# A change to a kernel

A Trainium2 kernel in raw Bass. Each change is traced through the code before it is run; then its result is given, and at the end why.

## The inputs

The reference program's inputs, by name, type and shape:

~~~text
x: float32 [2, 2048, 512]
ctx_1024: float32 [2, 128, 512]
mask_1xSxS2_ff0: float32 [1, 2048, 128]
L0_xattn_kernel_q: float32 [1, 1, 512, 512]
L0_xattn_kernel_k: float32 [1, 1, 512, 512]
L0_xattn_kernel_v: float32 [1, 1, 512, 512]
L0_xattn_bias_q: float32 [512]
L0_xattn_bias_k: float32 [512]
L0_xattn_bias_v: float32 [512]
L0_ffn_weight: float32 [512, 512]
L0_ffn_bias: float32 [512]
L1_xattn_W: float32 [512, 1024]
L1_xattn_b: float32 [512]
L1_ffn_Wg: float32 [512, 16]
L1_ffn_bg: float32 [16]
L1_ffn_w1: float32 [16, 512, 512]
L1_ffn_b1: float32 [16, 1]
L1_ffn_w2: float32 [16, 512, 512]
L1_ffn_b2: float32 [16, 1]
L1_ffn_w3: float32 [16, 512, 512]
L1_ffn_b3: float32 [16, 1]
~~~

## The kernel

This version passes the check below. Parts that the changes do not touch are left out, as marked.

~~~python
from collections import namedtuple
from contextlib import ExitStack
import numpy as np
import concourse.bass as bass
from concourse import mybir
F32 = mybir.dt.float32
F32R = mybir.dt.float32r
FP8 = mybir.dt.float8e4
U32 = mybir.dt.uint32
ALU = mybir.AluOpType
ACT = mybir.ActivationFunctionType
AX_X = mybir.AxisListType.X
P = 128
QBLK = 32
FP6_MAX = 7.5
FP6_TO_FP8 = 64.0
SCALE_FLOOR = 1e-30
LN_EPS = 1e-5
LOWEST = -3.0e38
def build(nc, io):
    B, S, D = io.x.shape
    KEYS = io.mask_t.shape[0]
    E = io.wg.shape[1]
    TOP = P
    C = D // P
    GRP = 4
    GT = GRP * P
    N = B * S // P
    G = N // GRP
    GB = G // B
    NB = D // QBLK
    SEG = G * E
    ROWS = B * E
    CB = B * KEYS
    assert D == 512 and KEYS == P and SEG == P and C == GRP and S % GT == 0
    ctx = ExitStack()
    sem_names = """
# ... lines 38 to 43 left out
        k_top k_cand k_self k_exp k_tr k_out k_pos a_soft
        a_w d_w g_w p_w p_tok a_thi d_tlo a_h d_hhi d_hlo g_hlo p_h p_y d_y
    """.split()
    sm = namedtuple("Semaphores", sem_names)(*[ctx.enter_context(nc.semaphore(n)) for n in sem_names])
    XR = 10
    RAW = 3
    WR = 5
    sem_x = [ctx.enter_context(nc.semaphore(f"x_in{i}")) for i in range(XR)]
    sem_mask = [ctx.enter_context(nc.semaphore(f"mask_in{i}")) for i in range(2)]
    sem_seg = [ctx.enter_context(nc.semaphore(f"logits_out{i}")) for i in range(2)]
    sem_bn = [ctx.enter_context(nc.semaphore(f"sums{i}")) for i in range(4)]
    sem_x3 = [ctx.enter_context(nc.semaphore(f"x3_out{i}")) for i in range(2)]
    sem_xn4 = [ctx.enter_context(nc.semaphore(f"xn4_out{i}")) for i in range(2)]
    sem_raw = [ctx.enter_context(nc.semaphore(f"raw_in{i}")) for i in range(RAW)]
    sem_tok = [[ctx.enter_context(nc.semaphore(f"tok_in{i}{b}")) for b in range(B)] for i in range(2)]
    sem_add = [ctx.enter_context(nc.semaphore(f"added{b}")) for b in range(B)]
    top = [-(-nc.sbuf_base // 64) * 64]
    def place(name, shape, dt=F32, at=None):
        size = int(np.prod(shape[1:])) * mybir.dt.size(dt)
        off = top[0] if at is None else at
        if at is None:
            top[0] = off + -(-size // 32) * 32
        return nc.alloc_sbuf_tensor_at(name, shape, dt, offset=off)
# ... lines 67 to 92 left out
    phase_base = top[0]
    wq_h, wq_l = place("wq_h", [P, C, D], F32R), place("wq_l", [P, C, D], F32R)
    at_wf = top[0]
    wf_h, wf_l = place("wf_h", [P, C, D], F32R), place("wf_l", [P, C, D], F32R)
# ... lines 97 to 127 left out
    KB = 1024
# ... lines 129 to 138 left out
    wv_h = place("wv_h", [P, C, D], F32R, at=at_wf)
    wv_l = place("wv_l", [P, C, D], F32R, at=at_wf + 8 * KB)
    wf8 = place("ffn_w_fp8", [P, C * D], FP8, at=at_lt)
    wstat = [place(f"ffn_w_stat{i}", [P, C * NB], at=at_seg + 256 * i) for i in range(3)]
    cmean = place("ctx_mean", [P, C * B], at=at_seg + KB)
    top[0] = phase_base
    left = [place(f"left{i}", [P, GT]) for i in range(3)]
    exps = place("exps", [P, GT])
    pos = place("pos", [P, TOP], U32)
    pack = place("pack", [P, 2 * TOP + 1])
    negm = place("negm", [P, 1])
    cand = place("cand", [ROWS, GB, 2 * TOP + 1])
    lv = [place(f"list_v{i}", [ROWS, 2 * TOP]) for i in range(2)]
    li = [place(f"list_i{i}", [ROWS, 2 * TOP]) for i in range(2)]
    ge = place("ge", [ROWS, TOP * 2])
    dif = place("dif", [ROWS, TOP * 2])
    top_v, top_i = place("top_v", [ROWS, TOP]), place("top_i", [ROWS, TOP])
    gmax = place("gmax", [ROWS, 4])
    eg = place("eg", [ROWS, GB])
    es = place("es", [ROWS, GB])
    w_raw = [place(f"w_raw{i}", [P, C, D]) for i in range(RAW)]
    w_h = [place(f"w_h{i}", [P, C, D], F32R) for i in range(WR)]
    w_l = [place(f"w_l{i}", [P, C, D], F32R) for i in range(WR)]
    tok = [place(f"tok{i}", [P, B, D]) for i in range(2)]
    tok_h, tok_l = place("tokT_h", [P, C, B * P], F32R), place("tokT_l", [P, C, B * P], F32R)
    h32 = [place(f"h32_{i}", [P, 2 * B * P]) for i in range(2)]
    h_h = [place(f"hT_h{i}", [P, C, B * P], F32R) for i in range(2)]
    h_l = [place(f"hT_l{i}", [P, C, B * P], F32R) for i in range(2)]
    y = [[place(f"y{i}{b}", [P, D]) for b in range(B)] for i in range(2)]
    assert top[0] <= nc.sbuf_usable_end, (top[0], nc.sbuf_usable_end)
    def banks(*names):
        return [ctx.enter_context(nc.psum_tensor(n, [P, GT], F32)) for n in names]
    ps = banks(*[f"bank{i}" for i in range(8)])
    ps_ta, ps_tb, ps_q, ps_av, ps_f, ps_c, ps_s = ps[0], ps[1], ps[2:4], ps[4], ps[5], ps[6], ps[7]
    ps_wf = (ps_ta, ps_av, ps_f, ps_c)
    ps_tok, ps_hid, ps_y = ps[0:2], ps[2:6], ps[6:8]
    def chunked(w):
        return w.rearrange("(c p) n -> p c n", p=P)
    def rows_on_all(v, n):
        return v.rearrange("(a n) -> a n", a=1).to_broadcast([P, n])
    def link(eng, ins, sem, chain):
        chain[0] += 1
        ins.then_inc(sem, 1)
        eng.wait_ge(sem, chain[0])
    def three_passes(pe, out, pairs):
        last = None
        n = 0
        for a_h, a_l, b_h, b_l in pairs:
            for a, b in ((a_h, b_h), (a_h, b_l), (a_l, b_h)):
                last = pe.matmul(out, a, b, start=(n == 0), stop=(n == 3 * len(pairs) - 1))
                n += 1
        return last
    def four_transposes(pe, bank, src):
        for c in range(C):
            last = pe.transpose(bank[:, c * P:(c + 1) * P], src[:, c * P:(c + 1) * P], ident[:, :])
        return last
    def blocks(t):
        return t.rearrange("p (n k) -> p n k", k=QBLK)
    def spread(s, n):
        return s.unsqueeze(2).to_broadcast([P, n, QBLK])
    def in4(bank):
        return bank[:, :].rearrange("p (c t) -> p c t", c=C)
    def batch(k):
        return k // (N // B)
    def cols(j):
        return slice((j % GRP) * P, (j % GRP + 1) * P)
    LAST = N + 3
    def valid(j):
        return 0 <= j < N
    def q_units(k):
        n = k + GRP + 1
        return (n // GRP, n % GRP, n) if 0 <= n < N else None
    def scores_of(k):
        g = (k + 1) // GRP
        return g if (k + 1) % GRP == 0 and 0 <= g < G else None
    def logits_of(k):
        g = (k - 6) // GRP
        return g if (k - 6) % GRP == 0 and 0 <= g < G else None
    def counts(order):
        at = {what: n + 1 for n, what in enumerate(order.split())}
        at["all"] = len(order.split())
        return at
    A = counts("wq ctx wk wv k k wc2 cm wf wf wf wf wc1")
    V = counts("wq ctx wk wg mean k k wf8 v v wf wf wf wf cm wc2 bias bias")
    T = counts("k k v v wf wf wf wf mix mix")
    GS = counts("half wv wf wc1")
    order = [(0, 0), (0, 1)]
    for e in range(1, E):
        order += [(e, 0), (e - 1, 2), (e, 1)]
    order += [(E - 1, 2)]
    when = {w: i for i, w in enumerate(order)}
    on_pool = [i < 4 or i % 3 == 2 for i in range(len(order))]
    lo_count = [sum(1 for n in range(i + 1) if on_pool[n] == on_pool[i]) for i in range(len(order))]
    AHEAD = 3
    def lo_done(eng, i):
        eng.wait_ge(sm.g_w if on_pool[i] else sm.d_w, lo_count[i])
    def phase1_over(eng):
        eng.wait_ge(sm.p_c, N)
        eng.wait_ge(sm.p_l, G)
        eng.wait_ge(sm.d_x3, N)
        eng.wait_ge(sm.a_l, G)
        for s in range(2):
            eng.wait_ge(sem_x3[s], 16 * (N // 2))
            eng.wait_ge(sem_xn4[s], 16 * (N // 2))
            eng.wait_ge(sem_seg[s], 16 * (G // 2))
    def setup_over(eng):
        eng.wait_ge(sm.a_set, A["all"])
        eng.wait_ge(sm.d_set, V["all"])
        eng.wait_ge(sm.p_set, T["all"])
    def w1_split(eng):
        eng.wait_ge(sm.g_set, GS["all"])
    def used(eng, i):
        e, layer = order[i]
        if layer == 2:
            eng.wait_ge(sm.p_y, B * (e + 1))
        else:
            eng.wait_ge(sm.p_h, 4 * e + 2 * layer + 2)
    block = ctx.enter_context(nc.Block())
    @block.sync
    def _(sp):
        def load_x(j):
            if j >= XR:
                sp.wait_ge(sm.d_x1, j - XR + 1)
            sp.dma_start(x_in[j % XR][:, :], x_tiles[j]).then_inc(sem_x[j % XR], 16)
        def load_mask(g):
            if g >= 2:
                sp.wait_ge(sm.d_s, g - 1)
            s = (g % GB) * GT
            sp.dma_start(mask[g % 2][:, :], io.mask_t[:, s:s + GT]).then_inc(sem_mask[g % 2], 16)
        x_tiles = io.x.rearrange("b (n p) d -> (b n) p d", p=P)
        out_tiles = io.out.rearrange("b (n p) d -> (b n) p d", p=P)
        xn4_tiles = io.xn4.rearrange("(n p) d -> n p d", p=P)
        load_x(0)
        sp.dma_start(ident[:, :], io.ident).then_inc(sm.c_ident, 16)
        load_x(1)
        sp.dma_start(stage[0][:, :, :], chunked(io.wq)).then_inc(sm.c_wq, 16)
        sp.dma_start(ctx_raw[:, :, :], chunked(io.ctx_t)).then_inc(sm.c_ctx, 16)
        load_x(2)
        sp.dma_start(stage[1][:, :, :], chunked(io.wk)).then_inc(sm.c_wk, 16)
        sp.dma_start(bq[:, :], io.bq).then_inc(sm.c_misc, 16)
        sp.dma_start(bk[:, :], io.bk).then_inc(sm.c_misc, 16)
        sp.dma_start(wg_raw[:, :, :], chunked(io.wg)).then_inc(sm.c_misc, 16)
        load_x(3)
        load_x(4)
        sp.dma_start(stage[2][:, :, :], chunked(io.wv)).then_inc(sm.c_wv, 16)
        sp.dma_start(vbias[:, :], rows_on_all(io.bv, D)).then_inc(sm.c_vbias, 16)
        load_x(5)
        sp.dma_start(stage[3][:, :, :], chunked(io.wf)).then_inc(sm.c_wf, 16)
        load_x(6)
        load_x(7)
        load_mask(0)
        sp.wait_ge(sm.a_set, A["wq"])
        sp.wait_ge(sm.d_set, V["wq"])
        sp.dma_start(stage[0][:, :, :], chunked(io.wc_t[0:D, :])).then_inc(sm.c_wc1, 16)
        sp.wait_ge(sm.a_set, A["wk"])
        sp.wait_ge(sm.d_set, V["wk"])
        sp.dma_start(stage[1][:, :, :], chunked(io.wc_t[D:2 * D, :])).then_inc(sm.c_wc2, 16)
        load_x(8)
        load_x(9)
        load_mask(1)
        sp.dma_start(bg[:, :], io.bg).then_inc(sm.c_late, 16)
        sp.dma_start(segbase[:, :], io.segbase).then_inc(sm.c_late, 16)
        sp.dma_start(fbias[:, :], rows_on_all(io.bf, D)).then_inc(sm.c_late, 16)
        for b in range(B):
            sp.dma_start(cbias[:, b, :], rows_on_all(io.bc, D)).then_inc(sm.c_late, 16)
        for dst, src in ((b1, io.b1), (b2, io.b2), (b3, io.b3)):
            sp.dma_start(dst[:, :], rows_on_all(src, E)).then_inc(sm.c_late, 16)
        for k in range(0, LAST + 1):
            if k + XR < N:
                load_x(k + XR)
            g = k // GRP
            if k % GRP == 0 and 1 < g + 1 < G:
                load_mask(g + 1)
            j = k - 3
            if valid(j):
                sp.wait_ge(sm.d_x3, j + 1)
                sp.dma_start(out_tiles[j], x3[j % 2][:, :]).then_inc(sem_x3[j % 2], 16)
                sp.wait_ge(sm.a_xn4, j + 1)
                sp.dma_start(xn4_tiles[j], xn4[j % 2][:, :]).then_inc(sem_xn4[j % 2], 16)
            g = logits_of(k - 1)
            if g is not None:
                sp.wait_ge(sm.a_l, g + 1)
                first = g // GB * E * GB + g % GB
                sp.dma_start(seg[first:first + (E - 1) * GB + 1:GB, :], lt[:, :]).then_inc(sem_seg[g % 2], 16)
        def load_raw(i):
            e, layer = order[i]
            if i >= RAW:
                sp.wait_ge(sm.a_w, i - RAW + 1)
                lo_done(sp, i - RAW)
            sp.dma_start(w_raw[i % RAW][:, :, :], chunked(io.w[layer][e])).then_inc(sem_raw[i % RAW], 16)
        phase1_over(sp)
        for i in range(RAW):
            load_raw(i)
        sp.wait_ge(sm.k_top, 1)
        sp.wait_ge(sm.a_soft, 1)
        sp.dma_start(cand[:, :, :], pack[:, :]).then_inc(sm.k_cand, 16)
        for i in range(RAW, len(order)):
            load_raw(i)
    @block.tensor
    def _(pe):
        def keep_warm(n, w):
            for _ in range(n):
                pe.matmul(ps_q[0][:, :], w[:, 0, 0:P], w[:, 0, :], start=True, stop=True)
        def t1(j):
            pe.wait_ge(sm.a_xn1, j + 1)
            if j == 0:
                pe.wait_ge(sm.c_ident, 16)
            if j >= 10:
                pe.wait_ge(sm.d_lo2, j - 9)
            elif j >= 1:
                pe.wait_ge(sm.d_lo1, j)
            four_transposes(pe, ps_tb, xn1).then_inc(sm.p_t1, 1)
        def t4(j):
            pe.wait_ge(sm.a_xn4, j + 1)
            pe.wait_ge(sm.d_lo3, min(j + 2, N))
            if j >= 1:
                pe.wait_ge(sm.d_lo4, j)
            four_transposes(pe, ps_ta, xn4[j % 2]).then_inc(sm.p_t4, 1)
        def t2(j):
            pe.wait_ge(sm.g_xd, j + 1)
            pe.wait_ge(sm.d_lo1, min(j + 10, N))
            if j >= 1:
                pe.wait_ge(sm.d_lo2, j)
            four_transposes(pe, ps_tb, xd).then_inc(sm.p_t2, 1)
        def t3(j):
            pe.wait_ge(sm.a_xn3, j + 1)
            if j >= 2:
                pe.wait_ge(sm.d_lo4, j - 1)
            elif j >= 1:
                pe.wait_ge(sm.d_lo3, j)
            four_transposes(pe, ps_ta, xn3).then_inc(sm.p_t3, 1)
        def q_chunk(g, c, n):
            if n == 0:
                pe.wait_ge(sm.a_set, A["wq"])
                pe.wait_ge(sm.d_set, V["wq"])
            pe.wait_ge(sm.d_lo1, GRP * (g + 1))
            if n >= 2:
                pe.wait_ge(sm.a_q, n - 1)
            xh, xl = xT1[g % 2]
            e = slice(c * P, (c + 1) * P)
            three_passes(pe, ps_q[n % 2][:, :], [(wq_h[:, d, e], wq_l[:, d, e], xh[:, d, :], xl[:, d, :])
                                                 for d in range(C)]).then_inc(sm.p_q, 1)
        def scores(g):
            b = g // GB
            pe.wait_ge(sm.g_qlo, GRP * (g + 1))
            if g == 0:
                pe.wait_ge(sm.d_set, V["v"])
            pe.wait_ge(sm.a_s, g)
            pe.wait_ge(sm.a_l, max(0, g - 1))
            keys = slice(b * KEYS, (b + 1) * KEYS)
            three_passes(pe, ps_s[:, :], [(k_h[:, c, keys], k_l[:, c, keys], q_h[:, c, :], q_l[:, c, :])
                                          for c in range(C)]).then_inc(sm.p_s, 1)
        def attend(j):
            g, b = j // GRP, batch(j)
            pe.wait_ge(sm.g_slo, g + 1)
            pe.wait_ge(sm.d_x1, j)
            three_passes(pe, ps_av[:, :], [(s_h[:, cols(j)], s_l[:, cols(j)], v_h[:, b, :], v_l[:, b, :])])\
                .then_inc(sm.p_av, 1)
        def ffn(j):
            pe.wait_ge(sm.d_lo2, j + 1)
            pe.wait_ge(sm.d_x2, j)
            three_passes(pe, ps_f[:, :], [(xd_h[:, d, :], xd_l[:, d, :], wf_h[:, d, :], wf_l[:, d, :])
                                          for d in range(C)]).then_inc(sm.p_f, 1)
        def mix(j):
            pe.wait_ge(sm.d_lo3, j + 1)
            pe.wait_ge(sm.d_x3, j)
            three_passes(pe, ps_c[:, :], [(x3_h[:, d, :], x3_l[:, d, :], wc_h[:, d, :], wc_l[:, d, :])
                                          for d in range(C)]).then_inc(sm.p_c, 1)
        def logits(g):
            pe.wait_ge(sm.d_lo4, GRP * (g + 1))
            pe.wait_ge(sm.a_s, min(g + 2, G))
            pe.wait_ge(sm.a_l, g)
            three_passes(pe, ps_s[0:E, :], [(wg_h[:, d, :], wg_l[:, d, :], x4_h[:, d, :], x4_l[:, d, :])
                                            for d in range(C)]).then_inc(sm.p_l, 1)
        def keys():
            pe.wait_ge(sm.a_set, A["wk"])
            pe.wait_ge(sm.d_set, V["wk"])
            for c in range(C):
                e = slice(c * P, (c + 1) * P)
                out = (ps_av, ps_f)[c // 2][:, (c % 2) * CB:(c % 2 + 1) * CB]
                last = three_passes(pe, out, [(tw_h[:, d, e], tw_l[:, d, e], ctx_h[:, d, :], ctx_l[:, d, :])
                                              for d in range(C)])
                if c % 2:
                    last.then_inc(sm.p_set, 1)
        def values():
            pe.wait_ge(sm.a_set, A["wv"])
            pe.wait_ge(sm.g_set, GS["wv"])
            for b in range(B):
                keys = slice(b * KEYS, (b + 1) * KEYS)
                three_passes(pe, (ps_c, ps_s)[b][:, :],
                             [(ctx_h[:, d, keys], ctx_l[:, d, keys], wv_h[:, d, :], wv_l[:, d, :])
                              for d in range(C)]).then_inc(sm.p_set, 1)
        def ffn_weights():
            pe.wait_ge(sm.g_set, GS["wf"])
            pe.wait_ge(sm.d_set, V["v"])
            for kc in range(C):
                for oc in range(C):
                    last = pe.transpose(ps_wf[kc][:, oc * P:(oc + 1) * P],
                                        stage[3][:, oc, kc * P:(kc + 1) * P], ident[:, :])
                last.then_inc(sm.p_set, 1)
        def mean_mix():
            pe.wait_ge(sm.a_set, A["wc2"])
            pe.wait_ge(sm.d_set, V["wc2"])
            for b in range(B):
                three_passes(pe, (ps_av, ps_f)[b][:, :],
                             [(cm_h[:, d * B + b, :], cm_l[:, d * B + b, :], tw_h[:, d, :], tw_l[:, d, :])
                              for d in range(C)]).then_inc(sm.p_set, 1)
        t1(0)
        t1(1)
        t1(2)
        t1(3)
        q_chunk(*q_units(-5))
        q_chunk(*q_units(-4))
        t1(4)
        keys()
        q_chunk(*q_units(-3))
        t1(5)
        q_chunk(*q_units(-2))
        values()
        t1(6)
        ffn_weights()
        t1(7)
        scores(0)
        q_chunk(*q_units(-1))
        t1(8)
        mean_mix()
        setup_over(pe)
        attend(0)
        for k in range(LAST + 1):
            if k == 1:
                w1_split(pe)
            if valid(k - 2):
                t3(k - 2)
            if valid(k - 1):
                ffn(k - 1)
            if valid(k + 9):
                t1(k + 9)
            if scores_of(k) is not None:
                scores(scores_of(k))
            if q_units(k):
                q_chunk(*q_units(k))
            if valid(k - 3):
                if not q_units(k):
                    if not valid(k + 6):
                        pe.wait_ge(sm.a_q, N)
                    keep_warm(8 if valid(k) else 12, wq_h)
                t4(k - 3)
            if valid(k):
                t2(k)
            if valid(k + 1):
                attend(k + 1)
            if valid(k - 2):
                mix(k - 2)
            if logits_of(k) is not None:
                if not valid(k):
                    keep_warm(6, wq_h)
                logits(logits_of(k))
        phase1_over(pe)
        pe.wait_ge(sm.k_out, 1)
        pe.transpose(ps[0][:, 0:ROWS], top_v[:, :], ident[0:ROWS, 0:ROWS]).then_inc(sm.k_tr, 1)
        pe.wait_ge(sm.k_out, 2)
        pe.transpose(ps[1][:, 0:ROWS], top_i[:, :], ident[0:ROWS, 0:ROWS]).then_inc(sm.k_tr, 1)
        def tokens(e):
            for b in range(B):
                pe.wait_ge(sem_tok[e % 2][b], 16 * (e // 2 + 1))
                if e == 0:
                    pe.wait_ge(sm.k_pos, 2)
                else:
                    pe.wait_ge(sm.d_tlo, B * (e - 1) + b + 1)
                four_transposes(pe, ps_tok[b], tok[e % 2][:, b, :]).then_inc(sm.p_tok, 1)
        def weights(i):
            pe.wait_ge(sm.a_w, i + 1)
            lo_done(pe, i)
            return w_h[i % WR], w_l[i % WR]
        def hidden(e, layer):
            i = when[(e, layer)]
            wh, wl = weights(i)
            if layer == 0:
                pe.wait_ge(sm.d_tlo, B * (e + 1))
                xh, xl = tok_h, tok_l
            else:
                pe.wait_ge(sm.g_hlo, 4 * e + 2)
                xh, xl = h_h[0], h_l[0]
            for pair in range(2):
                n = 4 * e + 2 * layer + pair
                if n >= 4:
                    pe.wait_ge(sm.a_h, n - 3)
                for o in range(2):
                    c = 2 * pair + o
                    f = slice(c * P, (c + 1) * P)
                    last = three_passes(pe, ps_hid[n % 4][:, o * B * P:(o + 1) * B * P],
                                        [(wh[:, d, f], wl[:, d, f], xh[:, d, :], xl[:, d, :]) for d in range(C)])
                last.then_inc(sm.p_h, 1)
            done(i)
        def done(i):
            pass
        def outputs(e):
            i = when[(e, 2)]
            wh, wl = weights(i)
            pe.wait_ge(sm.g_hlo, 4 * e + 4)
            for b in range(B):
                n = B * e + b
                if e >= 1:
                    pe.wait_ge(sm.d_y, n - 1)
                t = slice(b * P, (b + 1) * P)
                three_passes(pe, ps_y[b][:, :], [(h_h[1][:, d, t], h_l[1][:, d, t], wh[:, d, :], wl[:, d, :])
                                                 for d in range(C)]).then_inc(sm.p_y, 1)
        wh, _ = weights(0)
        pe.wait_ge(sm.k_pos, 2)
        keep_warm(17, wh)
        tokens(0)
        keep_warm(7, wh)
        for e in range(E):
            hidden(e, 0)
            if e + 1 < E:
                tokens(e + 1)
            if e >= 1:
                outputs(e - 1)
            hidden(e, 1)
        outputs(E - 1)
    @block.scalar
    def _(act):
        def norm(which, j, src, dst, sem, g_sem):
            act.wait_ge(g_sem, j + 1)
            r = rstd[which]
            n = j % slots[which]
            act.activation(dst[:, :], src[:, :], ACT.Identity, bias=r[:, n, 2:3], scale=r[:, n, 1:2])\
                .then_inc(sem, 1)
        def hi(sem, dst, src):
            act.activation(dst, src, ACT.Copy).then_inc(sem, 1)
        def setup(what):
            if what == "wq":
                act.wait_ge(sm.c_wq, 16)
                hi(sm.a_set, wq_h[:, :, :], stage[0][:, :, :])
            if what == "ctx":
                act.wait_ge(sm.c_ctx, 16)
                hi(sm.a_set, ctx_h[:, :, :], ctx_raw[:, :, :])
            if what == "wk":
                act.wait_ge(sm.c_wk, 16)
                hi(sm.a_set, tw_h[:, :, :], stage[1][:, :, :])
            if what == "k":
                act.wait_ge(sm.c_misc, CONSTS)
                kt = s32[:, :].rearrange("p (a t) -> p a t", a=2)
                for c in range(C):
                    act.wait_ge(sm.p_set, T["k"] - 1 + c // 2)
                    if c == 2:
                        act.wait_ge(sm.d_set, V["k"] - 1)
                    ins = act.activation(kt[:, c % 2, :], (ps_av, ps_f)[c // 2][:, (c % 2) * CB:(c % 2 + 1) * CB],
                                         ACT.Relu, bias=bk[:, c:c + 1])
                    if c % 2:
                        ins.then_inc(sm.a_set, 1)
            if what == "wv":
                act.wait_ge(sm.c_wv, 16)
                hi(sm.a_set, wv_h[:, :, :], stage[2][:, :, :])
            if what == "cm":
                act.wait_ge(sm.d_set, V["mean"])
                act.wait_ge(sm.p_set, T["v"])
                hi(sm.a_set, cm_h[:, :, :], cmean[:, :].unsqueeze(2).to_broadcast([P, C * B, P]))
            if what == "wf":
                for kc in range(C):
                    act.wait_ge(sm.p_set, T["wf"] - C + 1 + kc)
                    hi(sm.a_set, wf_h[:, kc, :], ps_wf[kc][:, :])
            if what == "wc1":
                act.wait_ge(sm.c_wc1, 16)
                act.wait_ge(sm.g_set, GS["wv"])
                hi(sm.a_set, wc_h[:, :, :], stage[0][:, :, :])
            if what == "wc2":
                act.wait_ge(sm.c_wc2, 16)
                act.wait_ge(sm.p_set, T["k"])
                hi(sm.a_set, tw_h[:, :, :], stage[1][:, :, :])
        def norm1(j):
            act.wait_ge(sm.p_t1, j)
            norm(0, j, x_in[j % XR], xn1, sm.a_xn1, sm.g_r1)
        def hi1(j):
            act.wait_ge(sm.p_t1, j + 1)
            act.wait_ge(sm.p_q, max(0, GRP * (j // GRP - 1)))
            hi(sm.a_hi1, xT1[j // GRP % 2][0][:, :, cols(j)], in4(ps_tb))
        def q_relu(g, c, n):
            if n == 0:
                act.wait_ge(sm.c_misc, CONSTS)
            act.wait_ge(sm.p_q, n + 1)
            if n >= 2:
                act.wait_ge(sm.g_qlo, n - 1)
            act.activation(q32[n % 2][:, :], ps_q[n % 2][:, :], ACT.Relu, bias=bq[:, c:c + 1])
            act.wait_ge(sm.p_s, g)
            act.activation(q_h[:, c, :], ps_q[n % 2][:, :], ACT.Relu, bias=bq[:, c:c + 1]).then_inc(sm.a_q, 1)
        def s_relu(g):
            act.wait_ge(sm.p_s, g + 1)
            act.wait_ge(sm.g_slo, g)
            if g == 0:
                act.wait_ge(sm.d_set, V["v"])
            act.activation(s32[:, :], ps_s[:, :], ACT.Relu, scale=float(D) ** -0.5).then_inc(sm.a_s, 1)
        norm1(0)
        hi1(0)
        norm1(1)
        setup("wq")
        hi1(1)
        norm1(2)
        setup("ctx")
        hi1(2)
        norm1(3)
        hi1(3)
        norm1(4)
        setup("wk")
        q_relu(*q_units(-5))
        setup("wv")
        q_relu(*q_units(-4))
        hi1(4)
        norm1(5)
        setup("k")
        q_relu(*q_units(-3))
        hi1(5)
        norm1(6)
        q_relu(*q_units(-2))
        setup("wc2")
        setup("cm")
        hi1(6)
        norm1(7)
        setup("wf")
        setup("wc1")
        hi1(7)
        norm1(8)
        s_relu(0)
        q_relu(*q_units(-1))
        hi1(8)
        norm1(9)
        setup_over(act)
        for k in range(LAST + 1):
            if k == 1:
                w1_split(act)
            j = k - 2
            if valid(j):
                act.wait_ge(sm.p_t3, j + 1)
                act.wait_ge(sm.p_c, j)
                hi(sm.a_hi3, x3_h[:, :, :], in4(ps_ta))
            j = k
            if valid(j):
                act.wait_ge(sm.d_st2, j + 1)
                act.wait_ge(sm.d_q8, j)
                act.activation(xc[:, :], x1[j % 2][:, :], ACT.Identity, bias=mv[1][:, j % 4, 0:1], scale=-1.0)\
                    .then_inc(sm.a_xc, 1)
            g = logits_of(k - 1)
            if g is not None:
                act.wait_ge(sm.p_l, g + 1)
                if g == 0:
                    act.wait_ge(sm.c_late, LATE)
                if g >= 1:
                    act.wait_ge(sem_seg[(g - 1) % 2], 16 * ((g - 1) // 2 + 1))
                act.activation(lt[:, :], ps_s[0:E, :], ACT.Identity, bias=bg[:, 0:1]).then_inc(sm.a_l, 1)
            j = k + 9
            if valid(j):
                hi1(j)
            j = k - 3
            if valid(j):
                if j >= 2:
                    act.wait_ge(sem_xn4[j % 2], 16 * (j // 2))
                    act.wait_ge(sm.p_t4, j - 1)
                norm(3, j, x3[j % 2], xn4[j % 2], sm.a_xn4, sm.g_r4)
            g = scores_of(k)
            if g is not None:
                s_relu(g)
            if q_units(k):
                q_relu(*q_units(k))
            j = k - 3
            if valid(j):
                act.wait_ge(sm.p_t4, j + 1)
                act.wait_ge(sm.p_l, j // GRP)
                hi(sm.a_hi4, x4_h[:, :, cols(j)], in4(ps_ta))
            j = k
            if valid(j):
                act.wait_ge(sm.p_t2, j + 1)
                act.wait_ge(sm.p_f, j)
                hi(sm.a_hi2, xd_h[:, :, :], in4(ps_tb))
            j = k - 1
            if valid(j):
                act.wait_ge(sm.p_t3, j)
                norm(2, j, x2[j % 2], xn3, sm.a_xn3, sm.g_r3)
            j = k + 10
            if valid(j):
                norm1(j)
        phase1_over(act)
        def split_hi(i):
            act.wait_ge(sem_raw[i % RAW], 16 * (i // RAW + 1))
            if i >= WR:
                used(act, i - WR)
            hi(sm.a_w, w_h[i % WR][:, :, :], w_raw[i % RAW][:, :, :])
        act.wait_ge(sm.k_exp, 1)
        act.activation(exps[:, :], seg[:, :], ACT.Exp, bias=negm[:, 0:1], accum_out=pack[:, 2 * TOP:2 * TOP + 1])\
            .then_inc(sm.a_soft, 1)
        for i in range(AHEAD):
            split_hi(i)
        act.wait_ge(sm.k_exp, 2)
        act.activation(eg[:, :], cand[:, :, 0], ACT.Exp, bias=gmax[:, 1:2]).then_inc(sm.a_soft, 1)
        act.wait_ge(sm.k_exp, 3)
        act.activation(ge[:, 0:TOP], top_v[:, :], ACT.Exp, bias=gmax[:, 1:2]).then_inc(sm.a_soft, 1)
        def token_hi(e):
            for b in range(B):
                act.wait_ge(sm.p_tok, B * e + b + 1)
                act.wait_ge(sm.p_h, max(0, 4 * (e - 1) + 2))
                hi(sm.a_thi, tok_h[:, :, b * P:(b + 1) * P], in4(ps_tok[b]))
        def relu(e, layer, pair):
            n = 4 * e + 2 * layer + pair
            act.wait_ge(sm.p_h, n + 1)
            if n >= 2:
                act.wait_ge(sm.g_hlo, n - 1)
            act.activation(h32[n % 2][:, :], ps_hid[n % 4][:, :], ACT.Relu, bias=(b1, b2)[layer][:, e:e + 1])\
                .then_inc(sm.a_h, 1)
        token_hi(0)
        nxt = AHEAD
        for e in range(E):
            if nxt < len(order):
                split_hi(nxt)
                nxt += 1
            relu(e, 0, 0)
            relu(e, 0, 1)
            if e + 1 < E:
                token_hi(e + 1)
            for _ in range(2):
                if nxt < len(order) and e > 0:
                    split_hi(nxt)
# ... lines 759 to 763 left out
    def _(dve):
        chain = [0]
        def then(ins):
            link(dve, ins, sm.d_chain, chain)
        bn_count = [0] * 4
        def sums(which, j, src):
            dve.bn_stats(bn6[which][:, j % 2, :], src[:, :]).then_inc(sem_bn[which], 1)
            bn_count[which] += 1
        def mean_var(which, j, sem):
            dve.wait_ge(sem_bn[which], bn_count[which])
            dve.bn_aggr(mv[which][:, j % slots[which], :], bn6[which][:, j % 2, :]).then_inc(sem, 1)
        def stats(which, j, src, sem):
            sums(which, j, src)
            mean_var(which, j, sem)
        def lo(sem, dst, src, hi_part):
            dve.tensor_tensor(dst, src, hi_part, ALU.subtract).then_inc(sem, 1)
        def quantise_scales(am, r75, sc, rec):
            then(dve.tensor_scalar(sc, am, r75, SCALE_FLOOR, ALU.mult, ALU.max))
            then(dve.reciprocal(rec, sc))
        def setup(what):
# ... lines 784 to 787 left out
            if what == "wq":
                dve.wait_ge(sm.a_set, A["wq"])
                lo(sm.d_set, wq_l[:, :, :], stage[0][:, :, :], wq_h[:, :, :])
            if what == "ctx":
                dve.wait_ge(sm.a_set, A["ctx"])
# ... lines 793 to 811 left out
            if what == "wf8":
                dve.wait_ge(sm.c_wf, 16)
                w = stage[3][:, :, :].rearrange("p c (n k) -> p (c n) k", k=QBLK)
                am, sc, rec = (t[:, :] for t in wstat)
                then(dve.tensor_reduce(am, w, AX_X, ALU.max, apply_absolute_value=True))
                quantise_scales(am, 1.0 / FP6_MAX, sc, rec)
                then(dve.tensor_scalar(rec, rec, 1.0 / FP6_TO_FP8, None, ALU.mult))
# ... lines 819 to 842 left out
        def stats1(j):
            dve.wait_ge(sem_x[j % XR], 16 * (j // XR + 1))
            stats(0, j, x_in[j % XR], sm.d_st1)
        def lo1(j):
            i = j // GRP % 2
            dve.wait_ge(sm.a_hi1, j + 1)
            lo(sm.d_lo1, xT1[i][1][:, :, cols(j)], in4(ps_tb), xT1[i][0][:, :, cols(j)])
        def s_mask(g):
            dve.wait_ge(sm.a_s, g + 1)
            dve.wait_ge(sem_mask[g % 2], 16 * (g // 2 + 1))
            dve.tensor_tensor(s32[:, :], s32[:, :], mask[g % 2][:, :], ALU.add).then_inc(sm.d_s, 1)
            dve.wait_ge(sm.d_s, g + 1)
            dve.wait_ge(sm.p_av, GRP * g)
            dve.tensor_copy(s_h[:, :], s32[:, :]).then_inc(sm.d_shi, 1)
# ... lines 857 to 889 left out
        for k in range(LAST + 1):
# ... lines 891 to 913 left out
            if valid(k):
                dve.wait_ge(sm.a_xc, k + 1)
                amax_of = dve.tensor_reduce(amax[:, :], blocks(xc[:, :]), AX_X, ALU.max, apply_absolute_value=True)
                amax_of.then_inc(sm.d_amax, 1)
            if valid(j):
# ... lines 919 to 965 left out
        for r in range(TOP // 8):
            now = seg if r == 0 else left[r % 3]
            eight = pack[:, 8 * r:8 * r + 8]
            chain[0] += 1
# ... lines 970 to 975 left out
            if r + 1 < TOP // 8:
                then(dve.match_replace(left[(r + 1) % 3][:, :], eight, now[:, :], LOWEST))
            else:
                then(dve.max_index(pos[:, 8 * r:8 * r + 8], eight, now[:, :]))
            last = now
# ... lines 981 to 984 left out
        def exchange(va, vb, ia, ib, hv, hi_i, lv_=None, lo_i=None, shape=None):
            m, d = shape(ge), shape(dif)
            dve.tensor_tensor(m, va, vb, ALU.is_ge)
            dve.tensor_tensor(hv, va, vb, ALU.max)
            if lv_ is not None:
                dve.tensor_tensor(lv_, va, vb, ALU.min)
            then(dve.tensor_tensor(d, ia, ib, ALU.subtract))
            then(dve.tensor_tensor(d, m, d, ALU.mult))
            if lo_i is not None:
                dve.tensor_tensor(lo_i, ia, d, ALU.subtract)
            return dve.tensor_tensor(hi_i, ib, d, ALU.add)
# ... lines 996 to 1028 left out
        def split_lo(i):
            if on_pool[i]:
                return
            dve.wait_ge(sm.a_w, i + 1)
            lo(sm.d_w, w_l[i % WR][:, :, :], w_raw[i % RAW][:, :, :], w_h[i % WR][:, :, :])
        def token_lo(e):
            for b in range(B):
                t = slice(b * P, (b + 1) * P)
                dve.wait_ge(sm.a_thi, B * e + b + 1)
                lo(sm.d_tlo, tok_l[:, :, t], in4(ps_tok[b]), tok_h[:, :, t])
        def hidden_hi(e, layer, pair):
            n = 4 * e + 2 * layer + pair
            dve.wait_ge(sm.a_h, n + 1)
            if layer == 0:
                dve.wait_ge(sm.p_h, 4 * e)
            else:
                dve.wait_ge(sm.p_y, B * e)
            src = h32[n % 2][:, :].rearrange("p (a t) -> p a t", a=2)
            dve.tensor_copy(h_h[layer][:, 2 * pair:2 * pair + 2, :], src).then_inc(sm.d_hhi, 1)
        def weighted(e, b):
            dve.wait_ge(sm.p_y, B * e + b + 1)
            if e >= 2:
                dve.wait_ge(sem_add[b], 16 * (e - 1))
            dve.tensor_scalar(y[e % 2][b][:, :], ps_y[b][:, :], b3[:, e:e + 1], vals[:, b * E + e:b * E + e + 1],
                              ALU.add, ALU.mult).then_inc(sm.d_y, 1)
        token_lo(0)
# ... lines 1055 to 1076 left out
    def _(pool):
        chain = [0]
        def then(ins):
            link(pool, ins, sm.g_chain, chain)
        def rstd_of(which, j, d_sem, sem):
            r, m = rstd[which][:, j % slots[which], :], mv[which][:, j % slots[which], :]
            pool.wait_ge(d_sem, j + 1)
            then(pool.tensor_scalar(r[:, 0:1], m[:, 1:2], LN_EPS, None, ALU.add))
            then(pool.tensor_tensor(r[:, 1:2], r[:, 0:1], eps_exp[:, :], ALU.pow))
            if which == 1:
                pool.tensor_scalar(r[:, 2:3], r[:, 1:2], 1.0 / FP6_MAX, None, ALU.mult).then_inc(sem, 1)
            else:
                pool.tensor_scalar(r[:, 2:3], m[:, 0:1], r[:, 1:2], -1.0, ALU.mult, ALU.mult).then_inc(sem, 1)
        def lo(sem, dst, src, hi_part):
            pool.tensor_tensor(dst, src, hi_part, ALU.subtract).then_inc(sem, 1)
        then(pool.memset(eps_exp[:, :], -0.5))
        pool.tensor_scalar(rstd[0][:, 0, 3:4], eps_exp[:, :], 1.0, None, ALU.mult).then_inc(sm.g_set, 1)
        def q_lo(g, c, n):
            pool.wait_ge(sm.a_q, n + 1)
            lo(sm.g_qlo, q_l[:, c, :], q32[n % 2][:, :], q_h[:, c, :])
        def s_lo(g):
            pool.wait_ge(sm.d_shi, g + 1)
            lo(sm.g_slo, s_l[:, :], s32[:, :], s_h[:, :])
        def rstd1(j):
            rstd_of(0, j, sm.d_st1, sm.g_r1)
# ... lines 1102 to 1157 left out
        def split_lo(i):
            if on_pool[i]:
                pool.wait_ge(sm.a_w, i + 1)
                lo(sm.g_w, w_l[i % WR][:, :, :], w_raw[i % RAW][:, :, :], w_h[i % WR][:, :, :])
        def gather(e):
            if e >= 2:
                pool.wait_ge(sm.p_tok, B * (e - 1))
            for b in range(B):
                r = b * E + e
                pool.indirect_dma_start(
                    out=tok[e % 2][:, b, :], out_offset=None, in_=io.xn4,
                    in_offset=bass.IndirectOffsetOnAxis(ap=ids[:, r:r + 1], axis=0),
                ).then_inc(sem_tok[e % 2][b], 16)
        def hidden_lo(e, layer, pair):
            n = 4 * e + 2 * layer + pair
            pool.wait_ge(sm.d_hhi, n + 1)
            src = h32[n % 2][:, :].rearrange("p (a t) -> p a t", a=2)
            part = slice(2 * pair, 2 * pair + 2)
            lo(sm.g_hlo, h_l[layer][:, part, :], src, h_h[layer][:, part, :])
        def add(e):
            for b in range(B):
                r = b * E + e
                pool.wait_ge(sm.d_y, B * e + b + 1)
                if e >= 1:
                    pool.wait_ge(sem_add[b], 16 * e)
                pool.indirect_dma_start(
                    out=out_rows, out_offset=bass.IndirectOffsetOnAxis(ap=ids[:, r:r + 1], axis=0),
                    in_=y[e % 2][b][:, :], in_offset=None, compute_op=ALU.add,
                ).then_inc(sem_add[b], 16)
# ... lines 1187 to 1213 left out
INPUTS = [
# ... lines 1215 to 1236 left out
CONSTS = 16 * 3
LATE = 16 * 8
def kernel(**inputs):
# ... lines 1240 to 1243 left out
    for name, of, layout in INPUTS:
        a = np.asarray(inputs[of])
        arrays[name] = np.ascontiguousarray(layout(a) if layout else a)
    arrays["ident"] = np.eye(P, dtype=np.float32)
    p = np.arange(P)
    arrays["segbase"] = (p // 64 * 2048 + p % 4 * 512).astype(np.float32).reshape(P, 1)
    for name, a in arrays.items():
        io[name] = nc.dram_tensor(name, a.shape, mybir.dt.from_np(a.dtype), kind="ExternalInput").ap()
    shape = arrays["x"].shape
    io["w"] = [io["w1"], io["w2"], io["w3"]]
    io["out"] = nc.dram_tensor("out", shape, F32, kind="ExternalOutput").ap()
    io["xn4"] = nc.dram_tensor("xn4", (shape[0] * shape[1], shape[2]), F32, kind="Internal").ap()
# ... lines 1256 to 1259 left out
~~~

## The check

Each version is built for the chip and then run in the instruction-level simulator with its race detector on. The run must end, and the outputs must be finite and agree with the reference within bounds. A version can fail by a data race, a semaphore race, a deadlock, NaN or inf, wrong values, a read of memory that it has not written, or a refusal by the build. The simulator fills memory that was never written with NaN and refuses most reads of bytes that still belong to an earlier tile. The race detector takes semaphore waits and drains, with what follows from them, as order. Queue order serves between TensorE's matmuls and transposes, except in the row-tile case below; on another engine it does not order a compute instruction's write after an earlier compute instruction's read, whatever the distance. It also counts as data races, when nothing orders them, two engines on one PSUM bank and 32-partition quadrant, reads included; two matmuls from different row tiles of one tiling mode into one bank and quadrant; and two Pool instructions in which different Q7 cores both read or both write the same 16 partitions, the cores being counted from each operand's start partition. A wait on an engine's compute instruction covers its earlier compute instructions. Most reads of SBUF or PSUM bytes last written under another tensor's name are refused, padding included.

## Change 1, to the kernel above

~~~diff
--- before.py
+++ after.py
@@ -545,11 +545,13 @@
                                                  for d in range(C)]).then_inc(sm.p_y, 1)
         wh, _ = weights(0)
         pe.wait_ge(sm.k_pos, 2)
-        keep_warm(17, wh)
+        keep_warm(10, wh)
         tokens(0)
-        keep_warm(7, wh)
+        keep_warm(8, wh)
         for e in range(E):
             hidden(e, 0)
+            if e == 0:
+                keep_warm(8, wh)
             if e + 1 < E:
                 tokens(e + 1)
             if e >= 1:
~~~

### Trace

1. The diff, in order.
   - `keep_warm(17, wh)` becomes `keep_warm(10, wh)`. This is dummy matmuls into `ps_q[0]`, reading `w_h[0]`, with no semaphore.
   - `keep_warm(7, wh)` after `tokens(0)` becomes `keep_warm(8, wh)`, with the same buffers.
   - New: after `hidden(0, 0)`, when `e == 0`, `keep_warm(8, wh)`. It has the same buffers, in a new place before `tokens(1)`.

2. What one warm matmul touches: `pe.matmul(ps_q[0][:, :], w[:, 0, 0:P], w[:, 0, :], start=True, stop=True)`. `ps_q = ps[2:4]`, so the output is `ps[2]`: 128 partitions by 512 fp32, one whole 2 KiB bank. The operands are F32R in SBUF, K = 128, N = 512, the form the earlier calls already have, and legal. With `start=True` each overwrites the bank; the Trainium skill says the first matmul of a group clears the bank's written bits and overwrites.

3. First two calls: is `ps[2]` free there? It was last used in phase 1 by `q_chunk` and warm matmuls. ACT reads it in `q_relu`, which increments `a_q`. PE has waited `pe.wait_ge(sm.a_q, N)` in the loop, on the trips where `valid(k + 6)` is false and `valid(k - 3)` holds, so every q read is over. `tokens(0)` writes `ps_tok = ps[0:2]`, which are other banks. `wh` is `w_h[0]`, covered by `weights(0)`: `pe.wait_ge(sm.a_w, 1)`. Fewer or more repetitions leave this unchanged. Closed.

4. Third call: who else uses `ps[2]`? `ps_hid = ps[2:6]`, so `ps_hid[0]` is `ps[2]`, the same bank under the same tensor name. `hidden(0, 0)` runs pairs 0 and 1:
   - pair 0: n = 0, no `a_h` wait since `n >= 4` is false. 2 × 12 matmuls go into `ps_hid[0]` = `ps[2]`, columns `o * B * P` up. B is 2, because `h32` holds `2 * B * P` columns copied from one 512-column bank. The last increments `p_h` to 1.
   - pair 1: n = 1, into `ps[3]`, `p_h` to 2.
   - `done(i)` is `pass`.

   So at the return `ps[2]` holds the expert-0 hidden result of pair 0, not yet known to be consumed.

5. The consumer is ACT in `relu(0, 0, 0)`: n = 0, `act.wait_ge(sm.p_h, 1)`, then `act.activation(h32[0][:, :], ps_hid[0][:, :], ACT.Relu, ...).then_inc(sm.a_h, 1)`. It reads all 512 columns of `ps[2]`. Question: is there a PE wait between `hidden(0, 0)` and the new matmuls that requires `a_h >= 1`? The new call stands directly after `hidden(e, 0)`, and `keep_warm` has no wait in it. The waits on PE before it, from `weights(0)` on, are `a_w`, `lo_done(pe, 0)`, `k_pos`, `sem_tok`, and `d_tlo >= 2`. None of these follows from `relu(0, 0, 0)`, which itself needs `p_h = 1` from that same `hidden`. The next PE wait that would imply the read, `g_hlo >= 2` in `hidden(0, 1)`, comes later in the queue. Nothing orders the ACT read against the new PE writes of `ps[2]`.

6. Could time separate them? Pair 1's 24 matmuls run between the increment and the new writes, so ACT may well have finished or may be reading. That is elapsed time, not a wait, and the check counts only waits and drains. The Trainium skill also warns that a TensorE write and a ScalarE read on one bank and quadrant at once is a collision, not an arbitration. If the write comes first, the relu would take `w_h[0]` products instead, giving wrong numbers too.

7. Other side of the new call: `w_h[0]` is next written by `split_hi(5)`, which waits `used(act, 0)`, that is `p_h >= 2`. That count is reached before the new matmuls. On the printed lines ACT passes `relu(1, 0, 0)`, `p_h >= 5`, ahead of the fifth split, and that increment is issued by PE after the new call. Lines 759 to 763 are left out, so any split there is not judged. `tokens(1)` writes `ps[0:2]`, and `hidden(0, 1)` uses `ps[4]` and `ps[5]`; neither needs `ps[2]`.

8. Weighing: the first two count changes are harmless. The third places whole-bank writes to `ps[2]` right after its result is published by `p_h` and before any wait on its reader, so it is unordered on every schedule. Wrong values are only possible, depending on timing. The forecast is a data race between PE writes and the ACT read of `ps_hid[0]`.

Verdict before the run: it fails with a data race (chance of passing: 3 in 100).

### Result

The version failed with a data race.

~~~text
PsumBankConflict: PSUM bank conflict (core 0): PE WRITE(bank2) and the earlier Activation READ(bank2) both use PSUM bank 2, partitions 0-31, and nothing orders them: the earlier instruction is Activation instruction #361 and engine PE is only synchronized with Activation instructions through #359.
Prior Instruction I-6846 : ACT Activation wait:S[p_h]>=1 out=[dt.float32@h32_0_191_set:[[512, 128], [1, 512]]] in=[dt.float32@bank2_set:[[512, 128], [1, 512]], dt.float32@b1_58_set:[[16, 128], [1, 1]], 1, 0] func=ActivationFunctionType.Relu  update:S[a_h]++1
Current Instruction I-3479 :  PE Matmult out=[dt.float32@bank2_set:[[512, 128], [1, 512]]] in=[dt.float32r@w_h0_177_set:[[2048, 128], [1, 512]], dt.float32r@w_h0_177_set:[[2048, 128], [1, 128]]] start_tensor_calc=True stop_tensor_calc=True tile_size=(128, 128) tile_position=(0, 0) 
~~~

## Trying a fix

Step 5 found this: Activation #361, waiting `p_h>=1`, is `relu(0, 0, 0)` reading bank 2; I-3479 is a new warm matmul, with PE synchronized only through #359. The repair needs a free bank: `ps_y[0]`, idle until `outputs(0)`. Waiting on `a_h` would hold the warm-up behind ACT.

~~~diff
--- before.py
+++ after.py
@@ -337,7 +337,7 @@
     @block.tensor
     def _(pe):
-        def keep_warm(n, w):
+        def keep_warm(n, w, bank=ps_q[0]):
             for _ in range(n):
-                pe.matmul(ps_q[0][:, :], w[:, 0, 0:P], w[:, 0, :], start=True, stop=True)
+                pe.matmul(bank[:, :], w[:, 0, 0:P], w[:, 0, :], start=True, stop=True)
         def t1(j):
             pe.wait_ge(sm.a_xn1, j + 1)
@@ -552,5 +552,5 @@
             hidden(e, 0)
             if e == 0:
-                keep_warm(8, wh)
+                keep_warm(8, wh, ps_y[0])
             if e + 1 < E:
                 tokens(e + 1)
~~~

`ps_y[0]` is `ps[6]`, phase 1's `ps_c`; `phase1_over(pe)` waits `d_x3` to N, which likely covers its last reader. `outputs(0)` overwrites the bank later in PE order. ACT reaches `split_hi(5)` only after `token_hi(1)`, whose `p_tok` counts follow the warm matmuls, so `w_h[0]` stays safe. No count or space changes. The small remaining risk is a left-out reader of bank 6. Chance of passing: 94 in 100.

The patched version passed the check.

The run confirms that the eight warm matmuls fit in bank 6 and that the check is now clean; the patched version was not run on a chip. The patch cures the fault: it adds no wait and keeps every part of the change. The forecast guessed at left-out lines for bank 6's last phase 1 reader; the run found no conflict there. The printed lines show no other place to mend.

## Why change 1 failed

The check's text gives the rule: two engines on one PSUM bank and quadrant need a wait between them, reads included. In the passing kernel both expert-phase warm calls stood before `hidden(0, 0)`, when the bank held no unread result. On a chip, by the Trainium skill's PSUM page, an overlap raises `PSUM_COLLISION` and spoils the read; a late relu would read warm-up products.

The trace in hindsight. Steps 4 and 5 decided it, and their recounts hold: 24 matmuls per pair, `p_h` at 2 on return, and no earlier PE wait that implies `a_h >= 1`. Step 3 names too many trips for the wait on `a_q`: it also stands under `if not q_units(k)`, so at k = N - 6, where `q_units(k)` still gives a unit, PE does not issue it. The trips from k = N - 5 to N + 2 do, so that step's conclusion stands. Step 7 has a false phrase, "ahead of the fifth split": on the printed lines the fifth is `split_hi(4)`, which ACT issues before `relu(1, 0, 0)`. The one meant, `split_hi(5)`, is the sixth. The step's caveat about lines 759 to 763 was not needed for that buffer: `token_hi(1)` stands before them and waits for `p_tok` counts that PE raises only after the new call, so any split there is ordered too. The runs leave open step 6's question of whether the accesses overlap in time on a chip.

To carry over. When a matmul is moved or added, a dummy one included, resolve its PSUM alias to a bank number and the quadrants that it writes. Waits or drains, with what follows from them, must order it before or after every access of another engine there, and after the reader of any result that it overwrites.
